# A change to a kernel

A Trainium2 kernel in raw Bass. Each change is traced through the code before it is run; then its result is given, and at the end why.

## The inputs

From the reference program:

~~~python
kernel_name = 'mk_macaron_d4_jaxref_r8_22bfd1'
~~~

The reference program's inputs, by name, type and shape:

~~~text
L0_attn_x: float32 [4, 1024, 128]
L0_attn_qkv_w: float32 [128, 384]
L0_attn_qkv_b: float32 [384]
L0_attn_out_w: float32 [128, 128]
L0_attn_out_b: float32 [128]
L0_attn_g_attn: float32 [128]
L0_attn_b_attn: float32 [128]
L0_attn_g1: float32 [128]
L0_attn_b1: float32 [128]
L0_attn_g2: float32 [128]
L0_attn_b2: float32 [128]
L0_attn_w_ctx: float32 [128, 128]
L0_attn_w_x: float32 [128, 128]
L0_attn_b_inl: float32 [128]
L0_attn_ff_w1: float32 [128, 512]
L0_attn_ff_b1: float32 [512]
L0_attn_ff_w2: float32 [512, 128]
L0_attn_ff_b2: float32 [128]
L0_ffn_w_gate: float32 [352, 128]
L0_ffn_w_up: float32 [352, 128]
L0_ffn_w_down: float32 [128, 352]
L1_attn_W_qkv: float32 [128, 384]
L1_attn_b_qkv: float32 [384]
L1_attn_W_out: float32 [128, 128]
L1_attn_b_out: float32 [128]
L1_ffn_gate_w: float32 [8, 128]
L1_ffn_gate_up_proj: float32 [8, 1024, 128]
L1_ffn_down_proj: float32 [8, 128, 512]
L2_attn_W_qkv: float32 [128, 384]
L2_attn_W_out: float32 [128, 128]
L2_ffn_shared_w1: float32 [512, 128]
L2_ffn_shared_w2: float32 [128, 512]
L2_ffn_experts_w1: float32 [8, 512, 128]
L2_ffn_experts_w2: float32 [8, 128, 512]
L2_ffn_gate_w: float32 [8, 128]
L3_attn_Wq: float32 [128, 128]
L3_attn_Wk: float32 [128, 128]
L3_attn_Wv: float32 [128, 128]
L3_attn_Wo: float32 [128, 128]
L3_ffn_w1_w: float32 [512, 128]
L3_ffn_w1_s: float32 [512]
L3_ffn_w2_w: float32 [512, 128]
L3_ffn_w2_s: float32 [512]
L3_ffn_h1_w: float32 [512, 512]
L3_ffn_h1_s: float32 [512]
L3_ffn_h2_w: float32 [512, 512]
L3_ffn_h2_s: float32 [512]
L3_ffn_w3_w: float32 [128, 512]
L3_ffn_w3_s: float32 [128]
~~~

## The kernel

This version passes the check below. Parts that the changes do not touch are left out, as marked.

~~~python
import collections
import itertools
from contextlib import ExitStack, contextmanager
import numpy as np
import concourse.bass as bass
from concourse import mybir
F32 = mybir.dt.float32
BF16 = mybir.dt.bfloat16
U32 = mybir.dt.uint32
F32R = mybir.dt.float32r
ALU = mybir.AluOpType
ACT = mybir.ActivationFunctionType
# ... lines 13 to 15 left out
TILES = BATCH * SEQ // P
CT = 4
CW = CT * P
CHUNKS = TILES // CT
# ... lines 20 to 47 left out
        for before in USED:
# ... lines 49 to 77 left out
class Head:
    def __init__(self, st, g, n):
# ... lines 80 to 87 left out
        self.s_stats, self.s_mv, self.s_ve, self.s_rstd, self.s_xn = (
# ... lines 89 to 104 left out
    def normalise(self, v):
        v.wait_ge(self.s_rstd, 1)
        for k in range(self.n):
            last = v.tensor_scalar(self.xn[:, k, :], flat(tile_of(self.g.x, k)), self.mv[:, k, 0:1],
                                   self.rstd[:, k:k + 1], ALU.subtract, ALU.mult)
        last.then_inc(self.s_xn, 1)
# ... lines 111 to 113 left out
class Front:
    def __init__(self, st, g):
# ... lines 116 to 125 left out
        self.s_stats, self.s_mv, self.s_ve, self.s_rstd, self.s_xn, self.s_turned, self.s_copied = (
# ... lines 127 to 151 left out
    def normalise(self, v, c, u, signal=True):
        if c == 0 and self.head:
            v.sem_inc(self.s_xn, 1)
            return
        v.wait_ge(self.s_rstd, c + 1)
        v.wait_ge(self.s_turned, c + 1)
        for k in range(CT):
            last = v.tensor_scalar(self.xn[:, u, k, :], flat(tile_of(self.g.x, c * CT + k)), self.mv[:, u, k, 0:1],
                                   self.rstd[:, u, k:k + 1], ALU.subtract, ALU.mult)
        if signal:
            last.then_inc(self.s_xn, 1)
        return last
    def turn(self, pe, c, u, source=None):
        pe.wait_ge(self.s_xn, c + 1)
# ... lines 166 to 174 left out
TOPK, EXPERTS = 2, 8
GATES = 4
GT = 8
GROUPS_T = TILES // GT
SLOTS = TILES * TOPK + EXPERTS - 1
PAIRED = TILES * TOPK
# ... lines 181 to 195 left out
        self.before, self.slot, self.trash, self.steps, self.lower, self.lane, self.inside, self.token = (
            self.table[:, e - w:e] for e, w in zip(ends, widths))
# ... lines 198 to 202 left out
def sparse_stage(nc, g, name, parts, w_all, w_down, gate_w, gated, lines, room, xrows, ys, loaded, prefetch=None, ahead=0):
# ... lines 204 to 207 left out
    shared = not gated
    halves = 2 if gated else 1
    T, E = TILES, EXPERTS
    W = E * HID
    up_hi, up_lo = (st.sb(f"up_{n}", [P, halves * W]) for n in ("hi", "lo"))
    xn = lines[:, 0:T * P].rearrange("p (t n) -> p t n", n=P)
    both = lines[:, 0:4 * TOPK * CW].rearrange("p (c r k n) -> p c r k n", c=4, r=TOPK, k=CT)
    R, YB = (8, 8) if gated else (24, 8)
    fetched = [gathers_behind(s, gated) for s in range(-1, SLOTS)]
    xr = room[:, 0:R * P].rearrange("p (r n) -> p r n", n=P) if gated else st.sb("xr", [P, R, P])[:]
    h, hT, silu = (room[:, at:at + 2 * CW].rearrange("p (u n) -> p u n", u=2) for at in (1024, 2048, 3072))
    y = room[:, 4208:4208 + YB * P].rearrange("p (u n) -> p u n", n=P)
    lanes = room[:, 2048:2048 + GT * P].bitcast(BF16).rearrange("p (u k n) -> p u k n", u=2, k=GT)
    cells = room[:, 3072:3072 + GT * 2 * SLOTS].bitcast(BF16).rearrange("p (u k n) -> p u k n", u=2, k=GT)
    left = room[:, 4208 + YB * P:]
    def scratch(name, *shape):
        nonlocal left
        n = int(np.prod(shape))
        if left.shape[1] < n:
            return st.sb(name, [P, *shape])[:]
        taken, left = left[:, 0:n], left[:, n:]
        dims = "abc"[:len(shape)]
        return taken.rearrange(f"p ({' '.join(dims)}) -> p {' '.join(dims)}", **dict(zip(dims, shape)))
    xT = st.sb("xT", [P, CHUNKS, CW])[:] if shared else None
    rawT = xr[:, 8:16, :].rearrange("p (u k) n -> p u (k n)", u=2) if shared else h
    across = xr[:, 0:8, :].rearrange("p (h k) n -> p h (k n)", h=2)
    gates, mean = st.sb("gates", [P, GATES * (P + 32)]), st.sb("mean", [P, P])
    scaled = st.sb("scaled_diff", [P, T])
    minus, shift = st.sb("minus", [P, GROUPS_T, GT]), st.sb("shift", [P, GROUPS_T, GT])
    stats = st.sb("ln_stats", [P, GROUPS_T, GT, 6])
    mv = st.sb("ln_mv", [P, GROUPS_T, GT, 2])
    ve = st.sb("ln_ve", [P, GROUPS_T, GT])
    rstd = st.sb("ln_rstd", [P, GROUPS_T, GT])
    t1, t2, ones, oq = scratch("t1", T, E), scratch("t2", T, E), scratch("ones", TOPK, T, E), scratch("oq", TOPK, T, E)
    count, inc, over, step = scratch("count", E, T), scratch("inc", E, T), scratch("over", E, T), scratch("step", SLOTS, 7)
    tops = st.sb("tops", [P, TOPK, T])
    pick = st.sb("pick", [P, T])
    diff = st.sb("diff", [P, T])
    fall = st.sb("fall", [P, T])
    share = st.sb("share", [P, T])
    weight = st.sb("weight", [P, TOPK, T])
    tot = st.sb("tot", [P, E], BF16)
    tiles_e = st.sb("tiles_e", [P, E])
    tri = st.sb("tri", [P, E, E])
    prev = st.sb("prev", [P, E])
    base = st.sb("base", [P, E])
    posf = st.sb("posf", [P, PAIRED])
    hi = st.sb("hi", [P, PAIRED])
    lo = st.sb("lo", [P, PAIRED])
    f1, f2, f3, f4 = (st.sb(f"f{i}", [P, SLOTS]) for i in range(4))
    rowi = st.sb("row_index", [P, SLOTS], U32)
    dest = st.sb("dest_index", [P, SLOTS], U32)
    woff = st.sb("woff", [P, SLOTS], U32)
    x_hi, x_lo = st.sb("x_hi", [P, 2, P]), st.sb("x_lo", [P, 2, P])
    h_all = st.sb("h_all", [P, 2, CW]) if shared else None
    bank = [st.ps(f"bank{i}") for i in range(8)]
    ps_g, ps_p, ps_t, ps_l = bank[0], bank[3], bank[4:6], bank[6]
    ps_a = (bank[7], bank[3])
    ps_d = [bank[2 if c == 1 else 1] for c in range(CHUNKS)]
    A, B, psH = (bank[0:2], (bank[2], bank[7]), bank[4:6]) if gated else (bank[4:6], None, bank[6:8])
    psX, psY = bank[3], bank[6] if gated else bank[2]
    (s_stats, s_mv, s_ve, s_rstd, s_stored, s_turned, s_copied, s_logits, s_chain, s_fall, s_tot, s_cells, s_table,
     s_wl) = (st.sem(n) for n in (
        "stats", "mv", "ve", "rstd", "stored", "turned", "copied", "logits", "chain", "fall", "tot", "cells", "table",
        "w_loaded"))
    s_xn = [st.sem(f"xn{i}") for i in range(GROUPS_T)]
    s_blank, s_average, s_centred, s_across, s_aside_copied, s_shift = (
        st.sem(n) for n in ("blank", "average", "centred", "across", "across_copied", "shift"))
    s_sup, s_sh, s_sdn, s_sadd = (st.sem(n) for n in ("sh_up", "sh_h", "sh_down", "sh_added"))
    s_xt, s_xhi, s_xlo, s_gate, s_up, s_silu, s_h, s_ht, s_hc, s_down, s_y = (
        st.sem(n) for n in ("x_turned", "x_hi", "x_lo", "gate", "up", "silu", "h", "h_turned", "h_copied", "down", "y"))
    s_yl = [st.sem(f"y_loaded{i}") for i in range(4)]
    s_scaled = st.sem("scaled")
    s_aside = st.sem("lanes_aside")
    OTHERS = (1, 3, 5, 7)
    s_first, s_pair, s_sum = st.sem("cells_first"), st.sem("pair"), st.sem("sum")
    s_row, s_sc = g.s_row, g.s_scattered
    rows0 = [16 * g.rows_fetched[i] for i in range(R)]
    for i in range(R):
        g.rows_fetched[i] += len(range(i, SLOTS, R))
    outs0 = [g.sparse_runs * 16 * len(range(i, SLOTS, YB)) for i in range(YB)]
    g.sparse_runs += 1
# ... lines 290 to 297 stand in the diff
    with st.block() as block:
        @block.sync
        def _(sp):
            for part, t in zip(parts, (up_hi, up_lo)):
                for f in range(halves):
                    cols = slice(f * W, (f + 1) * W)
                    sp.dma_start(t[:, cols], part[:, cols]).then_inc(s_wl, 16)
            for i in range(GROUPS_T):
                sp.wait_ge(s_xn[i], 1)
                to = xrows.rearrange("(p t) n -> p t n", t=T)[:, i * GT:(i + 1) * GT, :]
                sp.dma_start(to, group(i)).then_inc(s_stored, 16)
            if prefetch:
                prefetch(sp)
            for i in range(YB):
                sp.wait_ge(s_sc[i], outs0[i] + 16 * len(range(i, SLOTS, YB)))
            sp.wait_ge(s_stored, 16 * GROUPS_T)
            for c in range(CHUNKS):
                if c >= 4:
                    sp.wait_ge(s_sum, c - 3)
                src = ys[0:YROWS, :].rearrange("(p r t) n -> p r t n", r=TOPK, t=T)[:, :, c * CT:(c + 1) * CT, :]
                for rank in range(TOPK):
                    sp.dma_start(both[:, c % 4, rank], src[:, rank]).then_inc(s_yl[c % 4], 16)
        @block.gpsimd
        def _(p):
            def power(i):
                if i == 0 and took:
                    p.sem_inc(s_ve, 2)
                    p.sem_inc(s_rstd, 1)
                    p.sem_inc(s_shift, 1)
                    return
                p.wait_ge(s_mv, i + 1)
                p.tensor_tensor(ve[:, i, :], mv[:, i, :, 1], g.eps[:], ALU.add).then_inc(s_ve, 1)
                p.tensor_scalar(minus[:, i, :], mv[:, i, :, 0], -1.0, None, ALU.mult).then_inc(s_ve, 1)
                p.wait_ge(s_ve, 2 * i + 2)
                p.tensor_tensor(rstd[:, i, :], ve[:, i, :], g.mhalf[:], ALU.pow).then_inc(s_rstd, 1)
                p.wait_ge(s_rstd, i + 1)
                p.tensor_tensor(shift[:, i, :], minus[:, i, :], rstd[:, i, :], ALU.mult).then_inc(s_shift, 1)
            p.memset(mean[:], 1.0 / P).then_inc(s_blank, 1)
            p.memset(gates[:], 0.0).then_inc(s_blank, 1)
            for i in range(GROUPS_T):
                power(i)
            p.wait_ge(s_chain, DIFF)
            p.wait_ge(s_rstd, GROUPS_T)
            p.tensor_tensor(scaled[:, 0:GT], diff[:, 0:GT], took.rstd[:, 0:GT] if took else rstd[:, 0, :], ALU.mult).then_inc(s_fall, 1)
            p.tensor_tensor(scaled[:, GT:T], diff[:, GT:T], rstd[:, 1:GROUPS_T, :].rearrange("p i k -> p (i k)"), ALU.mult).then_inc(s_fall, 1)
            p.wait_ge(s_fall, 2)
            p.tensor_tensor(fall[:], g.inv_e[:, 0:1].to_broadcast([P, T]), scaled[:], ALU.pow).then_inc(s_fall, 1)
            p.wait_ge(s_chain, PLACED)
            for n in range(GROUPS_T * TOPK):
                if n >= 2:
                    p.wait_ge(s_table, n - 1)
                for k in OTHERS:
                    j = n * GT + k
                    last = p.tensor_scalar(lanes[:, n % 2, k, :], r.laneb[:], lo[:, j:j + 1], None, ALU.is_equal)
                last.then_inc(s_aside, 1)
            def gather(s):
                if s >= R:
                    p.wait_ge(s_xt, s - R + 1)
                p.indirect_dma_start(xr[:, s % R, :], None, xrows, bass.IndirectOffsetOnAxis(ap=rowi[:, s:s + 1], axis=0)).then_inc(s_row[s % R], 16)
            def scatter(s):
                p.wait_ge(s_y, s + 1)
                p.indirect_dma_start(ys, bass.IndirectOffsetOnAxis(ap=dest[:, s:s + 1], axis=0), y[:, s % YB, :], None).then_inc(s_sc[s % YB], 16)
            p.wait_ge(s_stored, 16 * GROUPS_T)
            p.wait_ge(s_chain, ROWS)
            for s in range(fetched[0]):
                gather(s)
            p.wait_ge(s_chain, DEST)
            for s in range(SLOTS):
                scatter(s)
                for n in range(fetched[s], fetched[s + 1]):
                    gather(n)
            if head:
                head.power(p)
        @block.tensor
        def _(pe):
            def turn(c):
                if c >= 2:
                    pe.wait_ge(s_copied, c - 1)
                for k in range(CT):
                    mm = pe.transpose(ps_t[c % 2][:, k * P:(k + 1) * P], flat(tile_of(g.x, c // 4 * 4 * CT + k * 4 + c % 4)), g.ident[:])
                mm.then_inc(s_turned, 1)
            def logits_across(c):
                pe.wait_ge(s_copied, c + 1)
                pe.matmul(ps_a[c // 4][:], gates[:, c % 4 * P:(c % 4 + 1) * P], rawT[:, c % 2, :],
                          start=(c % 4 == 0), stop=(c % 4 == 3)).then_inc(s_across, 1)
            def logits(half):
                pe.wait_ge(s_aside_copied, half + 1)
                for k in range(CT):
                    at = (half * CT + k) * 4 * E
                    mm = pe.matmul(ps_l[:, at:at + 4 * E], across[:, half, k * P:(k + 1) * P],
                                   g.ident[:].rearrange("p (q n) -> p q n", n=32)[:, :, 0:E], start=True, stop=True)
                mm.then_inc(s_logits, 1)
            def turn_xn(c):
                if c < CHUNKS and shared:
                    pe.wait_ge(s_xn[c // 2], 1)
                    pe.wait_ge(s_copied, CHUNKS + max(0, c - 1))
                    for k in range(CT):
                        mm = pe.transpose(ps_t[c % 2][:, k * P:(k + 1) * P], group(c // 2)[:, c % 2 * CT + k, :], g.ident[:])
                    mm.then_inc(s_turned, 1)
            units = iter(range(UNITS))
            def all_down(i):
                c, j = i // 4, i % 4
                pe.wait_ge(s_sh, i + 1)
                if j == 0 and c >= 2:
                    pe.wait_ge(s_sadd, 1 if c == 2 else c)
                for k in range(CT):
                    mm = pe.matmul(ps_d[c][:, k * P:(k + 1) * P], h_all[:, i % 2, k * P:(k + 1) * P],
                                   w_down[:, E * HID + j * P:E * HID + (j + 1) * P], start=(j == 0 and k == 0),
                                   stop=(j == 3 and k == CT - 1), skip_group_check=True)
                mm.then_inc(s_sdn, 1)
            def always(n):
                for i in itertools.islice(units, n):
                    if i:
                        pe.wait_ge(s_sh, i)
                    c, j = i // 4, i % 4
                    pe.wait_ge(s_copied, CHUNKS + c + 1)
                    pe.matmul(ps_g[:], w_all[:, j * P:(j + 1) * P], xT[:, c, :], start=True, stop=True).then_inc(s_sup, 1)
                    if i and i != BEFORE:
                        all_down(i - 1)
                    if i == UNITS - 1:
                        all_down(i)
            turn(0)
            turn(1)
            for sem, n in loaded:
                pe.wait_ge(sem, n)
            pe.wait_ge(s_blank, 1)
            pe.matmul(ps_l[:, T * E:T * E + E], mean[:], gate_w, start=True, stop=True).then_inc(s_average, 1)
            pe.wait_ge(s_centred, 1)
            for c in range(CHUNKS):
                logits_across(c)
                if c + 2 < CHUNKS:
                    turn(c + 2)
                if c == 5:
                    logits(0)
            logits(1)
# ... lines 433 to 445 stand in the diff
                pe.wait_ge(s_cells, n + 1)
                for k in range(GT):
# ... lines 448 to 453 stand in the diff
            if shared:
                all_down(BEFORE - 1)
            def turn_x(s):
                pe.wait_ge(s_row[s % R], rows0[s % R] + 16 * (s // R + 1))
                if s:
                    pe.wait_ge(s_xlo, s)
                pe.transpose(psX[:, 0:P], xr[:, s % R, :], g.ident[:]).then_inc(s_xt, 1)
            at = {}
            def place(s):
                at[s] = pe.value_load(woff[0:1, s:s + 1], min_val=0, max_val=7 * HID)
            def up(s):
                pe.wait_ge(s_xlo, s + 1)
                if s >= 2:
                    pe.wait_ge(s_h, s - 1)
                for half, out in ((0, A), (1, B))[:halves]:
                    mm = product(pe, out[s % 2][:], (x_hi[:, s % 2, :], x_lo[:, s % 2, :]),
                                 [t[:, half * W:(half + 1) * W][:, bass.ds(at[s], HID)] for t in (up_hi, up_lo)])
                    mm.then_inc(s_up if half == halves - 1 else s_gate, 1)
            def turn_h(s):
                pe.wait_ge(s_h, s + 1)
                if s >= 2:
                    pe.wait_ge(s_hc, s - 1)
                for j in range(4):
                    mm = pe.transpose(psH[s % 2][:, j * P:(j + 1) * P], h[:, s % 2, j * P:(j + 1) * P], g.ident[:])
                mm.then_inc(s_ht, 1)
            def down(s):
                pe.wait_ge(s_hc, s + 1)
                if s:
                    pe.wait_ge(s_y, s)
                elif shared:
                    pe.wait_ge(s_sadd, 2)
                for j in range(4):
                    mm = pe.matmul(psY[:, 0:P], hT[:, s % 2, j * P:(j + 1) * P], w_down[:, j * P:][:, bass.ds(at[s], P)],
                                   start=(j == 0), stop=(j == 3))
                mm.then_inc(s_down, 1)
            pe.wait_ge(s_chain, WOFF)
            pe.wait_ge(s_wl, 32 * halves)
            turn_x(0)
            place(0)
            for s in range(SLOTS + 2):
                if s < SLOTS:
                    up(s)
                if s + 1 < SLOTS:
                    turn_x(s + 1)
                    place(s + 1)
                if 1 <= s <= SLOTS:
                    turn_h(s - 1)
                always(1)
                if s >= 2:
                    down(s - 2)
        @block.scalar
        def _(a):
            units = iter(range(UNITS))
            def copy(c):
                a.wait_ge(s_turned, c + 1)
                if c >= 2:
                    a.wait_ge(s_across, c - 1)
                a.activation(rawT[:, c % 2, :], ps_t[c % 2][:], ACT.Identity).then_inc(s_copied, 1)
# ... lines 512 to 526 stand in the diff
                    a.activation(xT[:, c, :], ps_t[c % 2][:], ACT.Identity).then_inc(s_copied, 1)
            def always(n):
                for i in itertools.islice(units, n):
                    a.wait_ge(s_sup, i + 1)
                    if i >= 2:
                        a.wait_ge(s_sdn, i - 1)
                    a.activation(h_all[:, i % 2, :], ps_g[:], ACT.Silu).then_inc(s_sh, 1)
            normalise(0) if took else None
            for c in range(CHUNKS):
                copy(c)
                if c == 5:
                    copy_across(0)
            copy_across(1)
            if not took:
# ... lines 541 to 555 stand in the diff
                    if s >= 2:
                        a.wait_ge(s_h, s - 1)
                    a.activation(silu[:, s % 2, :], A[s % 2][:], ACT.Silu).then_inc(s_silu, 1)
                else:
                    a.wait_ge(s_up, s + 1)
                    if s >= 2:
                        a.wait_ge(s_ht, s - 1)
                    a.activation(h[:, s % 2, :], A[s % 2][:], ACT.Silu).then_inc(s_h, 1)
            def copy_h(s):
                a.wait_ge(s_ht, s + 1)
                if s >= 2:
                    a.wait_ge(s_down, s - 1)
                a.activation(hT[:, s % 2, :], psH[s % 2][:], ACT.Identity).then_inc(s_hc, 1)
            def take_y(s):
                a.wait_ge(s_down, s + 1)
                if s >= YB:
                    a.wait_ge(s_sc[s % YB], outs0[s % YB] + 16 * (s // YB))
                a.activation(y[:, s % YB, :], psY[:, 0:P], ACT.Identity).then_inc(s_y, 1)
            for s in range(SLOTS + 2):
                if s < SLOTS:
                    active(s)
                if gated and 1 <= s <= SLOTS:
                    copy_h(s - 1)
                always(1)
                if s >= 2:
                    take_y(s - 2)
            a.wait_ge(s_chain, WEIGHTS)
            for c in range(CHUNKS):
                a.wait_ge(s_yl[c % 4], 16 * TOPK * (c // 4 + 1))
                for k in range(CT):
                    yk = both[:, c % 4, 1, k, :]
                    last = a.activation(yk, yk, ACT.Identity, scale=weight[:, 1, c * CT + k:c * CT + k + 1])
                last.then_inc(s_scaled, 1)
        @block.vector
        def _(v):
            link = Chain(v, s_chain)
            wide = [P, T, E]
            falling = g.falling[:, 0:E].unsqueeze(1).to_broadcast(wide)
            logit = ps_l[:, 0:T * E].rearrange("p (t e) -> p t e", e=E)
            def statistics(i):
                if i == 0 and took:
                    v.sem_inc(s_stats, 1)
                    v.sem_inc(s_mv, 1)
                    return
                for k in range(GT):
                    last = v.bn_stats(stats[:, i, k, :], flat(tile_of(g.x, i * GT + k)))
                last.then_inc(s_stats, 1)
                v.wait_ge(s_stats, i + 1)
                for k in range(GT):
                    last = v.bn_aggr(mv[:, i, k, :], stats[:, i, k, :])
                last.then_inc(s_mv, 1)
            def normalise(i):
                v.wait_ge(s_rstd, i + 1)
                for k in range(GT):
                    last = v.tensor_scalar(xn[:, i * GT + k, :], flat(tile_of(g.x, i * GT + k)), mv[:, i, k, 0:1],
                                           rstd[:, i, k:k + 1], ALU.subtract, ALU.mult)
                last.then_inc(s_xn[i], 1)
            def centre():
                v.wait_ge(s_blank, 2)
                v.wait_ge(s_average, 1)
                v.tensor_tensor(gates[:].rearrange("p (q n) -> p q n", q=GATES)[:, :, 0:E], gate_w.unsqueeze(1).to_broadcast([P, GATES, E]),
                                ps_l[:, T * E:T * E + E].unsqueeze(1).to_broadcast([P, GATES, E]), ALU.subtract).then_inc(s_centred, 1)
            def add(c):
                v.wait_ge(s_sdn, 4 * (c + 1))
                xt = tile_of(g.x, c * CT, CT)
                v.scalar_tensor_tensor(xt, ps_d[c][:].rearrange("p (k n) -> p k n", k=CT), 0.5, xt, ALU.mult, ALU.add).then_inc(s_sadd, 1)
            centre()
            for i in range(GROUPS_T):
                statistics(i)
            normalise(1)
            link.start(0)
            v.wait_ge(s_logits, 2)
            for row, rank in ((logit, 0), (t2[:], 1)):
                link.then(v.tensor_reduce(tops[:, rank, :], row, AX.X, ALU.max))
                link.then(v.tensor_tensor(t1[:], row, tops[:, rank, :].unsqueeze(2).to_broadcast(wide), ALU.is_equal))
                link.then(v.tensor_tensor(t1[:], t1[:], falling, ALU.mult))
                link.then(v.tensor_reduce(pick[:], t1[:], AX.X, ALU.max))
                link.then(v.tensor_tensor(ones[:, rank], falling, pick[:].unsqueeze(2).to_broadcast(wide), ALU.is_equal))
                if rank == 0:
                    link.then(v.scalar_tensor_tensor(t2[:], ones[:, 0], -3.0e38, logit, ALU.mult, ALU.add))
            link.then(v.tensor_tensor(diff[:], tops[:, 0, :], tops[:, 1, :], ALU.subtract))
            assert link.at == DIFF
            link.then(v.tensor_tensor(count[:].rearrange("p e t -> p t e"), ones[:, 0], ones[:, 1], ALU.add))
            link.then(v.tensor_tensor_scan(flat(inc), r.inside, flat(count), 0.0, ALU.mult, ALU.add))
            link.then(v.tensor_copy(tot[:], inc[:, :, T - 1]))
            assert link.at == TOTAL
            v.wait_ge(s_tot, 1)
            link.then(v.tensor_tensor(over[:], ps_p[:, E:2 * E].unsqueeze(2).to_broadcast([P, E, T]),
                                      r.steps.unsqueeze(1).to_broadcast([P, E, T]), ALU.is_gt))
            link.then(v.tensor_reduce(tiles_e[:], over[:], AX.X, ALU.add))
            link.then(v.tensor_tensor(tri[:], r.lower, tiles_e[:].unsqueeze(1).to_broadcast([P, E, E]), ALU.mult))
            link.then(v.tensor_reduce(prev[:], tri[:], AX.X, ALU.add))
            link.then(v.scalar_tensor_tensor(base[:], prev[:], float(P), ps_p[:, 0:E], ALU.mult, ALU.add))
            link.then(v.tensor_tensor(inc[:], inc[:], base[:].unsqueeze(2).to_broadcast([P, E, T]), ALU.add))
            link.then(v.tensor_tensor(oq[:], ones[:], inc[:].rearrange("p e t -> p t e").unsqueeze(1).to_broadcast([P, TOPK, T, E]), ALU.mult))
            link.then(v.tensor_reduce(posf[:].rearrange("p (r t) -> p r t", r=TOPK), oq[:], AX.X, ALU.add))
            link.then(v.tensor_scalar(hi[:], posf[:], 1.0 / P, -(P + 1) / (2.0 * P), ALU.mult, ALU.add))
            link.then(v.tensor_scalar(hi[:], hi[:], ROUND, None, ALU.add))
            link.then(v.tensor_scalar(hi[:], hi[:], -ROUND, None, ALU.add))
            link.then(v.scalar_tensor_tensor(lo[:], hi[:], -float(P), posf[:], ALU.mult, ALU.add))
            assert link.at == PLACED
            for n in range(GROUPS_T * TOPK):
                if n >= 2:
                    v.wait_ge(s_table, n - 1)
                for k in range(GT):
                    j = n * GT + k
                    if k not in OTHERS:
                        v.tensor_scalar(lanes[:, n % 2, k, :], r.laneb[:], lo[:, j:j + 1], None, ALU.is_equal)
                    last = v.tensor_scalar(cells[:, n % 2, k, 0:SLOTS], r.slotb[:], hi[:, j:j + 1], float(j + 1), ALU.is_equal, ALU.mult)
                last.then_inc(s_first, 1)
                v.wait_ge(s_first, n + 1)
                v.tensor_scalar(cells[:, n % 2, :, SLOTS:2 * SLOTS], cells[:, n % 2, :, 0:SLOTS], 0.0, r.token, ALU.is_gt, ALU.mult).then_inc(s_cells, 1)
                if shared and n in (1, 5):
                    add(n // 4)
            link.at = PLACED
            v.wait_ge(s_table, GROUPS_T * TOPK)
            mark, token = ps_p[:, 2 * E:2 * E + SLOTS], ps_p[:, 2 * E + SLOTS:2 * E + 2 * SLOTS]
            link.then(v.tensor_scalar(f1[:], mark, PAIRED / 2 + 0.5, -float(T), ALU.is_gt, ALU.mult))
            link.then(v.scalar_tensor_tensor(f2[:], token, float(T), f1[:], ALU.mult, ALU.add))
            link.then(v.tensor_tensor(f2[:], mark, f2[:], ALU.add))
            link.then(v.tensor_scalar(rowi[:], f2[:], -1.0, 0.0, ALU.add, ALU.max))
            assert link.at == ROWS
            link.then(v.scalar_tensor_tensor(f3[:], mark, 0.5, r.trash, ALU.is_lt, ALU.mult))
            link.then(v.scalar_tensor_tensor(f4[:], token, float(PAIRED), f3[:], ALU.mult, ALU.add))
            link.then(v.scalar_tensor_tensor(dest[:], mark, -1.0, f4[:], ALU.add, ALU.add))
            assert link.at == DEST
            link.then(v.tensor_tensor(step[:], r.slot.unsqueeze(2).to_broadcast([P, SLOTS, 7]),
                                      prev[:, 1:E].unsqueeze(1).to_broadcast([P, SLOTS, 7]), ALU.is_ge))
            link.then(v.tensor_reduce(f1[:], step[:], AX.X, ALU.add))
            link.then(v.tensor_scalar(woff[:], f1[:], float(HID), None, ALU.mult))
            assert link.at == WOFF
            if shared:
                add(2)
            def halve_x(s):
                v.wait_ge(s_xt, s + 1)
                if s >= 2:
                    v.wait_ge(s_up, s - 1)
                upper(v, x_hi[:, s % 2, :], psX[:, 0:P]).then_inc(s_xhi, 1)
                v.wait_ge(s_xhi, s + 1)
                lower(v, x_lo[:, s % 2, :], psX[:, 0:P], x_hi[:, s % 2, :]).then_inc(s_xlo, 1)
            def multiply(s):
                v.wait_ge(s_silu, s + 1)
                v.wait_ge(s_up, s + 1)
                if s >= 2:
                    v.wait_ge(s_ht, s - 1)
                v.tensor_tensor(h[:, s % 2, :], silu[:, s % 2, :], B[s % 2][:], ALU.mult).then_inc(s_h, 1)
            def copy_h(s):
                v.wait_ge(s_ht, s + 1)
                if s >= 2:
                    v.wait_ge(s_down, s - 1)
                v.tensor_copy(hT[:, s % 2, :], psH[s % 2][:]).then_inc(s_hc, 1)
            halve_x(0)
            for s in range(SLOTS + 1):
                if s + 1 < SLOTS:
                    halve_x(s + 1)
                if gated and s < SLOTS:
                    multiply(s)
                if not gated and s >= 1:
                    copy_h(s - 1)
                if shared and s in (4, 8, 12, 16, 20):
                    add(2 + s // 4)
                if s == 20:
                    v.wait_ge(s_fall, 3)
                    link.then(v.tensor_scalar(share[:], fall[:], 1.0, None, ALU.add))
                    link.then(v.reciprocal(share[:], share[:]))
                    link.then(v.tensor_tensor(fall[:], fall[:], share[:], ALU.mult))
                    link.then(v.tensor_scalar(weight[:, 0, :], share[:], 0.5, None, ALU.mult))
                    link.then(v.tensor_scalar(weight[:, 1, :], fall[:], 0.5, None, ALU.mult))
            def weighted(c, rank):
                for k in range(CT):
                    t = c * CT + k
                    xt = flat(tile_of(g.x, t))
                    last = v.scalar_tensor_tensor(xt, both[:, c % 4, rank, k, :], weight[:, rank, t:t + 1], xt, ALU.mult, ALU.add)
                return last
            for c in range(CHUNKS + 1):
                if c < CHUNKS:
                    v.wait_ge(s_yl[c % 4], 16 * TOPK * (c // 4 + 1))
                    weighted(c, 0).then_inc(s_pair, 1)
                if c:
                    v.wait_ge(s_pair, c)
                    v.wait_ge(s_scaled, c)
                    xc = tile_of(g.x, (c - 1) * CT, CT)
                    v.tensor_tensor(xc, xc, both[:, (c - 1) % 4, 1], ALU.add).then_inc(s_sum, 1)
                if c == AT and head:
                    v.wait_ge(s_sum, 2)
                    head.statistics(v)
                if c == AT + 2 and head:
                    head.normalise(v)
def ffn3_stage(nc, g, name, w, parts, loaded, out=None, ahead=0):
    st = Stage(nc, name)
    FT = 4
    names = ("f3_w1", "f3_w2", "f3_h1", "f3_h2", "f3_w3")
    halves = {n: [st.sb(f"{n}_{half}", [P, k * CW]) for half in ("hi", "lo")] for n, k in zip(names, (1, 1, FT, FT, 1))}
    s_wld = [st.sem(f"w_loaded{i}") for i in range(4)]
    w3 = [half[:].rearrange("p (k n) -> p k n", k=FT) for half in halves["f3_w3"]]
    mids = [[half[:].rearrange("p (k n) -> p k n", k=FT) for half in halves[n]] for n in ("f3_h1", "f3_h2")]
    scale = w["f3_scale"]
    f = Front(st, g)
    head = Head(st, g, ahead) if ahead else None
    s = st.sb("silu", [P, 2, CW])
    x_hi, x_lo = st.sb("x_hi", [P, 2, CW]), st.sb("x_lo", [P, 2, CW])
    h_hi, h_lo = ([st.sb(f"hidden_{n}{i}", [P, FT, CW]) for i in range(3)] for n in ("hi", "lo"))
    h = [st.sb("hidden0", [P, FT, CW])]
    h += [w["room"][:, at:at + FT * CW].rearrange("p (k n) -> p k n", k=FT) for at in (CW, (1 + FT) * CW)]
    yT = w["room"][:, 0:CW]
    banks = [st.ps(f"bank{i}") for i in range(4)]
    pairs = [st.ps(f"pair{i}") for i in range(2)]
    ps_d = st.ps("ps_d")
    s_up, s_silu, s_down, s_y, s_back, s_summed = (st.sem(n) for n in ("up", "silu", "down", "y", "back", "summed"))
    s_mid = [st.sem(f"mid{i}") for i in range(2)]
    s_stored = st.sem("stored")
    s_hi, s_lo = ([st.sem(f"{n}{i}") for i in range(3)] for n in ("hi", "lo"))
    s_xhi, s_xlo = (st.sem(n) for n in ("x_hi", "x_lo"))
    s_h = [st.sem(f"h{i}") for i in range(3)]
    def left(c):
        return CHUNKS - 1 - c if isinstance(c, int) else 2
    with st.block() as block:
        @block.sync
        def _(sp):
            at = 0
            for n, s_got in zip(names, (s_wld[0], s_wld[0], s_wld[1], s_wld[2], s_wld[3])):
                width = halves[n][0].shape[1]
                for k in range(2):
                    sp.dma_start(halves[n][k][:], parts[k][:, at:at + width]).then_inc(s_got, 16)
                at += width
            if out is not None:
                rows = out.rearrange("b (n p) d -> p (b n) d", p=P)
                for c in range(CHUNKS):
                    sp.wait_ge(s_summed, c + 2)
                    sp.dma_start(rows[:, c * CT:(c + 1) * CT, :], tile_of(g.x, c * CT, CT)).then_inc(s_stored, 16)
                sp.wait_ge(s_stored, 16 * CHUNKS)
        @block.gpsimd
        def _(p):
            f.power(p, 0, 0)
            f.power(p, 1, 1)
            def body(c, u, last):
                if left(c) >= 2:
                    f.power(p, c + 2, u)
            over_chunks(p, body)
            if head:
                head.power(p)
        @block.tensor
        def _(pe):
            pe.sem_inc(f.s_turned, 2)
# ... lines 800 to 891 left out
        def _(v):
# ... lines 893 to 912 left out
            f.normalise(v, 0, 0)
            f.statistics(v, 1, 1)
            halve_x(0, 0)
            f.normalise(v, 1, 1)
# ... lines 917 to 925 left out
            def body(c, u, last):
                if left(c) >= 2:
                    f.statistics(v, c + 2, u)
                for j in range(FT):
# ... lines 930 to 934 left out
                    if j == 3 and last and head:
                        head.normalise(v)
                    if j == 1 and c:
                        summed(c - 1)
                    if j == 1 and left(c) >= 2:
                        f.normalise(v, c + 2, u)
# ... lines 941 to 969 left out
def linear_stage(nc, g, name, w, tables, q_scale, floor, loaded, ahead=0):
# ... lines 971 to 980 left out
    last = CHUNKS - 1
# ... lines 982 to 1004 left out
    with st.block() as block:
        @block.vector
        def _(v):
# ... lines 1008 to 1047 left out
            def add(c):
                v.wait_ge(s_out, c + 1)
                xt = tile_of(g.x, c * CT, CT)
                v.tensor_tensor(xt, result(c).rearrange("p (t n) -> p t n", n=P), xt, ALU.add).then_inc(s_x, 1)
            f.statistics(v, 0, 0)
            f.normalise(v, 0, 0)
            f.statistics(v, 1, 1)
            for c in range(CHUNKS):
                u = c % 2
                if c < last:
                    f.normalise(v, c + 1, 1 - u)
# ... lines 1059 to 1083 left out
            if head:
                head.normalise(v)
# ... lines 1086 to 1406 left out
def ffn0_stage(nc, g, name, w_up, w_down, prefetch=None, ahead=0):
# ... lines 1408 to 1423 left out
    last = CHUNKS - 1
    def blocks(ap):
        return ap.rearrange("p t (b k) -> p (t b) k", k=BLOCK)
    with st.block() as block:
        @block.vector
        def _(v):
# ... lines 1430 to 1437 left out
            def normalise(c):
                if c > last:
                    return
                if c == 0 and f.head:
                    v.sem_inc(f.s_xn, 1)
                    return
                v.wait_ge(f.s_rstd, c + 1)
                if c >= 2:
                    v.wait_ge(fx.s_pool, c - 1)
                for k in range(CT):
                    end = v.tensor_scalar(f.xn[:, c % 2, k, :], flat(tile_of(g.x, c * CT + k)), f.mv[:, c % 2, k, 0:1],
                                          f.rstd[:, c % 2, k:k + 1], ALU.subtract, ALU.mult)
                end.then_inc(f.s_xn, 1)
            def x_scales(c):
                if c > last:
                    return
                v.wait_ge(f.s_xn, c + 1)
# ... lines 1455 to 1475 left out
            def add(c):
                v.wait_ge(s_down, c + 1)
                xt = tile_of(g.x, c * CT, CT)
                v.scalar_tensor_tensor(xt, ps_d[:].rearrange("p (t n) -> p t n", n=P), 0.5, xt, ALU.mult, ALU.add).then_inc(s_sum, 1)
            statistics(0)
            statistics(1)
            normalise(0)
# ... lines 1483 to 1485 left out
            normalise(1)
# ... lines 1487 to 1491 left out
            normalise(2)
# ... lines 1493 to 1498 left out
            normalise(3)
            x_scales(3)
            h_inverses(0)
            for c in range(CHUNKS):
# ... lines 1503 to 1506 left out
                normalise(c + 4)
# ... lines 1508 to 1515 left out
            if head:
                v.wait_ge(s_sum, 3)
                head.statistics(v)
                head.normalise(v)
# ... lines 1520 to 1637 left out
class Steps:
# ... lines 1639 to 1648 left out
    def wait(self, eng, b, name):
        eng.wait_ge(self.sem, (b + 1) * self.per + self.names.index(name) + 1)
    def wait_before(self, eng, b, name):
        eng.wait_ge(self.sem, b * self.per + self.names.index(name) + 1)
# ... lines 1653 to 1696 left out
def qkv_stage(nc, g, name, w, affine, q_parts, k_parts, q_sb, k_sb, values, loaded):
# ... lines 1698 to 1705 left out
    last = CHUNKS - 1
# ... lines 1707 to 1712 left out
    with st.block() as block:
# ... lines 1714 to 1752 left out
        def _(v):
# ... lines 1754 to 1756 left out
            def once(c):
# ... lines 1758 to 1760 left out
                if not affine:
                    f.normalise(v, c, u)
# ... lines 1763 to 1765 left out
                else:
                    v.wait_ge(f.s_rstd, c + 1)
                    if c >= 2:
                        v.wait_ge(f.s_xn, c - 1)
# ... lines 1770 to 1775 left out
            def twice(c):
                u = c % 2
                if affine and c <= last:
                    v.wait_ge(f.s_turned, c + 1)
                    again.apply(v, [f.tiles(c)[:, k, :] for k in range(CT)], [xn2[:, u, k, :] for k in range(CT)], c, u).then_inc(f.s_xn, 1)
# ... lines 1781 to 1857 left out
def core_stage(nc, g, name, causal, q_parts, k_parts, m_dram, q_sb, k_sb, values, att, weights=()):
# ... lines 1859 to 1899 left out
    def order():
# ... lines 1901 to 1917 left out
        def normalise():
            events.append(("norm", *norms.popleft()[1], 0))
        def maximum():
# ... lines 1921 to 1928 left out
            if norms and norms[0][0] <= products:
                normalise()
            small()
        def weigh(step):
            if step >= 0:
                n, k = divmod(step, N2)
                events.append(("weigh", n, k, 0))
                if k in ends:
                    events.append(("move", n, ends.index(k), 0))
# ... lines 1938 to 1952 left out
        for n in range(N):
# ... lines 1954 to 1966 left out
            while not todo and norms:
                normalise()
# ... lines 1969 to 1971 left out
        normalise()
# ... lines 1973 to 2303 left out
def finish0_stage(nc, g, name, att, w, ahead=0):
# ... lines 2305 to 2341 left out
    with st.block() as block:
# ... lines 2343 to 2527 left out
        def _(v):
# ... lines 2529 to 2578 left out
            for b in rounds:
                tail, ahead = has(b - 1), has(b + 1)
                for i in range(ITERS):
# ... lines 2582 to 2600 left out
                    if b == BATCH and i == 6 and head:
                        head.normalise(v)
# ... lines 2603 to 2612 left out
def build(nc, d, out):
    g = Globals()
    with ExitStack() as stack:
# ... lines 2616 to 2621 left out
        g.head_mv, g.head_ve, g.head_rstd = sb("head_mv", [P, 2, GT, 2]), sb("head_ve", [P, 2, GT]), sb("head_rstd", [P, 2, GT])
        g.head_xn = [sb("head_xn0", [P, GT, P])[:], sb("head_xn1", [P, CT, P])[:]]
# ... lines 2624 to 2725 left out
        ffn0_stage(nc, g, "ffn0_second", w0_up, w0_down, later("l1", pairs1), ahead=GT)
# ... lines 2727 to 2731 left out
        sparse_stage(nc, g, "moe1_second", m1_parts, None, w1_down, w1_gate, True, expert_lines, w1_room, xrows, ys, [loaded["l1"]], later("l2", pairs2), ahead=GT)
        sparse_stage(nc, g, "moe2_first", m2_parts, w2_all, w2_down, w2_gate, False, expert_lines, w2_room, xrows, ys, [loaded["l2"]], later("a2", pairs_a2), ahead=CT)
        linear_stage(nc, g, "attn2", w_a2, tables, HD ** -0.5, (ALU.max, 1e-6), [loaded["a2"]], ahead=GT)
# ... lines 2735 to 2741 left out
    low, high, first, last = (np.zeros((half, P), np.float32) for _ in range(4))
# ... lines 2743 to 2827 left out
~~~

## The check

Each version is built for the chip and then run in the instruction-level simulator with its race detector on. The run must end, and the outputs must be finite and agree with the reference within bounds. A version can fail by a data race, a semaphore race, a deadlock, NaN or inf, wrong values, a read of memory that it has not written, or a refusal by the build. The simulator fills memory that was never written with NaN and refuses most reads of bytes that still belong to an earlier tile. The race detector takes semaphore waits and drains, with what follows from them, as order. Queue order serves between TensorE's matmuls and transposes, except in the row-tile case below; on another engine it does not order a compute instruction's write after an earlier compute instruction's read, whatever the distance. It also counts as data races, when nothing orders them, two engines on one PSUM bank and 32-partition quadrant, reads included; two matmuls from different row tiles of one tiling mode into one bank and quadrant; and two Pool instructions in which different Q7 cores both read or both write the same 16 partitions, the cores being counted from each operand's start partition. A wait on an engine's compute instruction covers its earlier compute instructions. Most reads of SBUF or PSUM bytes last written under another tensor's name are refused, padding included.

## Change 1, to the kernel above

~~~diff
--- before.py
+++ after.py
@@ -290,8 +290,9 @@
     DIFF, TOTAL, PLACED = 12, 15, 27
     ROWS, DEST, WOFF, WEIGHTS = PLACED + 4, PLACED + 7, PLACED + 10, PLACED + 15
     UNITS = 4 * CHUNKS if shared else 0
-    CHOOSING, PLACING, ASIDE, BEHIND = (1, 3, 1, 2) if shared else (0, 0, 0, 0)
+    CHOOSING, PLACING, ASIDE, BEHIND = (2, 3, 1, 2) if shared else (0, 0, 0, 0)
     AT = 4
+    TURNED_AT = (1, 2, 5, 6)
     BEFORE = CHOOSING + PLACING + ASIDE * (GROUPS_T * TOPK - 1) + BEHIND
     def group(i):
         return took.xn if i == 0 and took else xn[:, i * GT:(i + 1) * GT, :]
@@ -433,13 +434,11 @@
             for c in range(2):
                 turn_xn(c)
             always(CHOOSING)
-            for c in range(2, 4):
-                turn_xn(c)
             pe.wait_ge(s_chain, TOTAL)
             pe.matmul(ps_p[:, 0:E], r.beforeb[:], tot[:], start=True, stop=True)
             pe.matmul(ps_p[:, E:2 * E], r.ones[:], tot[:], start=True, stop=True).then_inc(s_tot, 1)
             always(PLACING)
-            for c in range(4, CHUNKS):
+            for c in range(2, 4):
                 turn_xn(c)
             for n in range(GROUPS_T * TOPK):
                 pe.wait_ge(s_aside, n + 1)
@@ -448,6 +447,8 @@
                     mm = pe.matmul(ps_p[:, 2 * E:2 * E + 2 * SLOTS], lanes[:, n % 2, k, :], cells[:, n % 2, k, :],
                                    start=(n == 0 and k == 0), stop=(n == GROUPS_T * TOPK - 1 and k == GT - 1), skip_group_check=True)
                 mm.then_inc(s_table, 1)
+                if n in TURNED_AT:
+                    turn_xn(4 + TURNED_AT.index(n))
                 if n + 1 < GROUPS_T * TOPK:
                     always(ASIDE)
             always(BEHIND)
@@ -512,15 +513,16 @@
             def copy_across(half):
                 a.wait_ge(s_across, 4 * half + 4)
                 a.activation(across[:, half, :], ps_a[half][:], ACT.Identity).then_inc(s_aside_copied, 1)
-            def normalise(i):
+            def normalise(i, some=range(GT)):
                 if i == 0 and took:
                     a.sem_inc(s_xn[0], 1)
                     return
                 a.wait_ge(s_shift, i + 1)
-                for k in range(GT):
+                for k in some:
                     last = a.activation(xn[:, i * GT + k, :], flat(tile_of(g.x, i * GT + k)), ACT.Identity, bias=shift[:, i, k:k + 1],
                                         scale=rstd[:, i, k:k + 1])
-                last.then_inc(s_xn[i], 1)
+                if GT - 1 in some:
+                    last.then_inc(s_xn[i], 1)
             def copy_xn(c):
                 if shared:
                     a.wait_ge(s_turned, CHUNKS + c + 1)
@@ -541,15 +543,22 @@
                 normalise(0)
             for c in range(2):
                 copy_xn(c)
-            for i in range(2, GROUPS_T):
-                normalise(i)
             always(CHOOSING)
+            normalise(2)
+            if not shared:
+                normalise(3)
+            always(PLACING)
             for c in range(2, 4):
                 copy_xn(c)
-            always(PLACING)
-            for c in range(4, CHUNKS):
-                copy_xn(c)
-            always(BEFORE - CHOOSING - PLACING)
+            if shared:
+                for n in range(GROUPS_T * TOPK):
+                    if n in TURNED_AT:
+                        copy_xn(4 + TURNED_AT.index(n))
+                    if n + 1 < GROUPS_T * TOPK:
+                        always(ASIDE)
+                    if n < GT // 2:
+                        normalise(3, range(2 * n, 2 * n + 2))
+            always(BEHIND)
             def active(s):
                 if gated:
                     a.wait_ge(s_gate, s + 1)
~~~

### Trace

1. Hunks in order.
 - Constants: CHOOSING goes 1 to 2 for the shared stage, so BEFORE moves with it; TURNED_AT = (1, 2, 5, 6) is new.
 - TensorE, first part: turn_xn(2..3) moves behind always(PLACING); turn_xn(4..7) leaves this place (ps_t banks 4 and 5, s_xn, s_turned, s_copied).
 - TensorE, table loop: turn_xn(4 + index) after the matmuls of n = 1, 2, 5, 6.
 - ScalarE normalise: takes a subset of k and increments s_xn[i] only with k = 7.
 - ScalarE order: normalise(2) after always(CHOOSING), copy_xn(2..3) after always(PLACING), copy_xn(4..7) and normalise(3) in pairs inside a loop over n (xn, xT, s_copied, h_all, s_sh).

2. Sizes. `if shared and s in (4, 8, 12, 16, 20)` with `add(2 + s // 4)` gives add(3) to add(7), and add(0) to add(2) stand elsewhere, so CHUNKS = 8, TILES = 32, GROUPS_T = 4, SLOTS = 71, UNITS = 32. The table loop has 8 trips. BEFORE was 1 + 3 + 7 + 2 = 13 and is now 2 + 3 + 7 + 2 = 14. For the gated stage it stays 0.

3. Can the transposes starve? On TensorE units 0 and 1 run, then TOTAL, then units 2, 3, 4. Unit 4 has c = 1 and waits `s_copied` >= 10; ScalarE issues copy_xn(0) and copy_xn(1) before its own always(CHOOSING), so 10 is reached. turn_xn(2) and turn_xn(3) wait s_xn[1] (from VectorE's `normalise(1)`) and s_copied 9 and 10. At n = 1 turn_xn(4) waits s_xn[2] and s_copied 11; ScalarE has done normalise(2) and copy_xn(2). At n = 2 it is 12, at n = 5 s_xn[3] and 13, at n = 6 14. Unit 8 at n = 3 needs 11; unit 12 in BEHIND needs 12. All are met.

4. Is s_xn[3] raised in time? ScalarE does pairs 0-1, 2-3, 4-5, 6-7 after units 5, 6, 7, 8, so the increment follows unit 8, issued by TensorE at n = 3. turn_xn(6) is at n = 5. One increment on the last instruction covers the earlier pairs on that engine. SP waits on s_xn[3] for its store, and the Pool engine waits on s_stored only after its lanes loop, so no circle closes here.

5. Does a late normalise meet VectorE's add on g.x? During the table loop VectorE writes chunks 0 and 1, tiles 0 to 7; normalise(2) and (3) read tiles 16 to 31. add(6) on tiles 24 to 27 waits on s_sdn counts that TensorE produces after it waited on s_xn[3]. Ordered.

6. Banks 4 and 5 also serve `A` in the expert loop. up(0) writes bank 4, last read by copy_xn(6); bank 5 is last read by copy_xn(7). ScalarE issues copy_xn(7) before unit 11's Silu, and TensorE waits `s_sh` >= 12 before unit 12, so both reads are over. Within ps_t, turn_xn(c) waits for copy_xn(c - 2). The table's accumulation is in bank 3, and the `first_mm` of a transpose clears bits only in its own bank, as the Trainium skill's page on PSUM states, so the interleaved transposes leave it intact.

7. Next, the effect of the extra early unit on the downs. In the prelude all_down runs 0 to 3 by unit 4, 4 to 10 at n = 0 to 6, then unit 12 runs down 11 and unit 13 runs down 12. Down 12 has c = 3, j = 0 and waits `s_sadd` >= 3, that is add(2). VectorE's add(2) needs s_sdn >= 12, met by down 11, and s_table = 8, met by then. It passes; then `all_down(BEFORE - 1)` is down 13, waiting s_sh 14, which ScalarE gives in always(BEHIND). s_sdn = 14 on entry to the expert loop.

8. Expert loop on TensorE. Each trip is up(s), turn_x(s + 1), turn_h(s - 1), always(1), down(s - 2). Units now begin at 14:
 - s = 0: unit 14, equal to BEFORE, no all_down.
 - s = 1: unit 15, down 14.
 - s = 2: unit 16, down 15, so s_sdn = 16.
 - s = 3: unit 17, down 16. Here c = 4, j = 0, and `pe.wait_ge(s_sadd, 1 if c == 2 else c)` waits for 4.

9. Who brings s_sadd to 4? Only `add` increments it: add(0), add(1), add(2) give 3, and the fourth is add(3), at VectorE's trip s = 4. In that trip `halve_x(s + 1)` comes first, as halve_x(5), whose first line is `v.wait_ge(s_xt, s + 1)`, so s_xt >= 6. TensorE increments s_xt once per turn_x: turn_x(0) before the loop, turn_x(1) to turn_x(4) in trips 0 to 3. At the wait of trip 3, s_xt is 5. turn_x(5) stands in trip 4 of TensorE, behind the wait that holds it.

10. Could another path release either side? VectorE's queue is in order, so add(3) cannot pass halve_x(5). TensorE's pull-ahead concerns weight loads, and the blocked wait precedes turn_x(5) in its program. No other printed line of this stage increments s_xt or s_sadd. copy_h(3), also before add(3), needs s_ht >= 4, from turn_h(3), likewise in TensorE's trip 4. The circle is closed at least twice.

11. Check against the earlier constant. With BEFORE = 13, down 16 came with unit 17 in trip s = 4, after turn_x(5) and turn_h(3) of the same trip; halve_x(5), copy_h(3) and add(3) could then run. It fitted with no trip to spare, and moving one unit into CHOOSING takes that trip away, since neither the VectorE trips (4, 8, ...) nor the wait were shifted.

12. Remaining places. In the gated stage always() has no units, turn_xn and copy_xn do nothing, and normalise(2) and normalise(3) run in the former order; nothing changes there. No new operand or buffer appears, so space and legality are unaltered.

13. Weighing. No race, stale read or value error was found before the expert loop of the shared stage. The circle of steps 8 to 10 holds on every schedule: TensorE would stay at s_sadd >= 4 in trip 3 and VectorE at s_xt >= 6 in trip 4, with the other engines queuing behind them. The forecast is a hang in `moe2_first`.

Verdict before the run: it deadlocks (chance of passing: 3 in 100).

### Result

The version deadlocked.

~~~text
DeadlockException: Deadlock detected!
simulate(): machine quiescent with 22 timeline(s) still parked — deadlock:
  Core 0: PE waits for DVE, DVE waits for PE.
  The program has branches, so an instruction said to be still to come may never run.
  Core 0: PE is stuck at I-41746 (Matmult, kernel.py:405): moe2_first_sh_added (Sem204) is 3 and must be >= 4. DVE I-46831 (TensorScalarPtr, kernel.py:630) would add 1, but comes 5 instructions after I-46823, where DVE is stuck; 4 more instructions would add to it.
  Core 0: DVE is stuck at I-46823 (EventSemaphore, just before kernel.py:69): moe2_first_x_turned (Sem203) is 5 and must be >= 6. PE I-41793 (Matmult, kernel.py:461) would add 1, but comes 20 instructions after I-41746, where PE is stuck; 65 more instructions would add to it.
  Core 0: SP is stuck at I-40611 (EventSemaphore, just after kernel.py:2650): scattered0 (Sem131) is 304 and must be >= 432. PL I-40834 (DMACopy, kernel.py:360) would add 16, but comes 43 instructions after I-40759, wh
~~~

## Trying a fix

Steps 8 to 10 of the trace found this fault. The message shows PE at `moe2_first_sh_added` 3 of 4 and DVE at `moe2_first_x_turned` 5 of 6, the predicted pair. VectorE's adds need to move one trip earlier, as step 11 implies, keeping the extra `CHOOSING` unit.

~~~diff
--- before.py
+++ after.py
@@ -722,6 +722,6 @@
                 if not gated and s >= 1:
                     copy_h(s - 1)
-                if shared and s in (4, 8, 12, 16, 20):
-                    add(2 + s // 4)
+                if shared and s in (3, 7, 11, 15, 19):
+                    add(3 + s // 4)
                 if s == 20:
                     v.wait_ge(s_fall, 3)
~~~

Downs 16, 20, 24 and 28 fall in TensorE trips 3, 7, 11 and 15, now the trips of add(3) to add(6). Before add(3), VectorE needs s_xt 5, s_ht 3 and s_sdn 16, all supplied ahead of the blocked wait. Down 31 comes in trip 17, before add(7) in trip 19. No count or space changes. The risk is a race or second fault hidden behind the first, most likely in the moved normalise and transposes. Chance of passing: 90 in 100.

The patched version passed the check.

The run confirms the retimed adds for all of `moe2_first`, with no race or second fault behind the deadlock; the patched version was not run on a chip. The patch cures the fault: it adds no wait and gives up no part of the change. It leaves no trip to spare, as before. Lowering `PLACING` from 3 to 2 would also bring `BEFORE` back to 13, but no run tested that.

## Why change 1 failed

The rule that decides comes from the code: a semaphore wait never ends when the increment it lacks stands, on each of two engines, behind that engine's wait for the other. Before the change the wait of down 16 came after `turn_x(5)` and `turn_h(3)` in TensorE's program, so VectorE could reach add(3). On a chip (not run) the same program order and waits would hang.

The trace in hindsight. The forecast of a hang in `moe2_first` was right, and steps 8 to 10 decided it. Step 11's account of the earlier kernel also recounts. The failing run ended at the deadlock, so it did not test the expert loop beyond TensorE's trip 3; it does show that the prelude traced in steps 3, 4 and 7 runs through to the expert loop. The patched version then ran to the end and passed, which bears out step 13's finding that nothing else was wrong before that loop. No deciding step rested on left-out lines.

To carry over. When a change moves interleaved work to another loop trip on one engine, recount each cross-engine wait in that work against the trip in which the other engine increments it, including the waits standing before that increment.
